# Edge-sum split into bf16 parts, final state stores, startup load order and matmul warm-up in a raw-synchronised GNN kernel

A Trainium2 kernel in raw Bass, reviewed for correctness before it was run.

## The reference

~~~python
import numpy as np
import jax
import jax.numpy as jnp
def _softmax(x, axis=-1):
    return jax.nn.softmax(x, axis=axis)
def _gelu(x):
    return jax.nn.gelu(x, approximate=True)
def _silu(x):
    return jax.nn.silu(x)
def _sigmoid(x):
    return jax.nn.sigmoid(x)
def _layernorm(x, axis=-1, eps=1e-05):
    m = jnp.mean(x, axis=axis, keepdims=True)
    v = jnp.var(x, axis=axis, keepdims=True)
    return (x - m) / jnp.sqrt(v + eps)
def _scatter_add(tgt, idx, src, axis=0):
    return tgt.at[idx].add(src)
def _segment_sum(src, seg, n):
    return jax.ops.segment_sum(src, seg, n)
kernel_name = 'mk_gnn_resnorm_d2_gnn_r8_7746ac'
def setup_inputs(seed: int=0):
    np.random.seed(seed)
    _w = jnp.asarray
    def _rec_inputs():
        import jax
        import jax.numpy as jnp
        _gk = jax.random.key(seed)
        x = -0.0002117 + 1 * jax.random.normal(jax.random.fold_in(_gk, 1), (12500, 256), jnp.float32)
        src = jax.random.randint(jax.random.fold_in(_gk, 2), (200000,), 0, 12500, jnp.int32)
        dst = jax.random.randint(jax.random.fold_in(_gk, 3), (200000,), 0, 12500, jnp.int32)
        _o = jnp.argsort(dst, stable=True)
        src = src[_o]
        dst = dst[_o]
        return (x, src, dst)
    x, src, dst = _rec_inputs()
    def _L0_gnn_setup():
        import jax, jax.numpy as jnp
        import numpy as np
        N, D_DIM, K, R = (12500, 256, 4, 16)
        E_RAND = 200000
        ETA, LAM, C = (0.5, 0.1, 0.5)
        key = jax.random.key(seed)
        k1, k2, k3, k4 = jax.random.split(key, 4)
        Z = jax.random.normal(k1, (N, D_DIM), jnp.float32)
        U = jax.random.normal(k2, (K, D_DIM, R), jnp.float32) / np.float32(np.sqrt(D_DIM))
        Dmat = jax.random.normal(k3, (D_DIM, D_DIM), jnp.float32) / np.float32(np.sqrt(D_DIM))
        head_w = jnp.ones((K,), jnp.float32) / K
        rnd = jax.random.randint(k4, (2, E_RAND), 0, N)
        loops = jnp.stack([jnp.arange(N), jnp.arange(N)])
        edge_index = jnp.concatenate([rnd, loops], axis=1)
        return {'Z': Z, 'U': U, 'Dmat': Dmat, 'head_w': head_w, 'edge_index': edge_index}
    _L0_gnn_all = _L0_gnn_setup()
    _L0_gnn_in = {k: v for k, v in _L0_gnn_all.items() if k in ('U', 'Dmat', 'head_w')}
    del _L0_gnn_all
    def _L1_gnn_setup():
        import jax, jax.numpy as jnp
        import numpy as np
        N, IN_CH, HEADS, OUT_CH, E = (6250, 256, 4, 64, 100000)
        key = jax.random.key(seed)
        k1, k2, k3, k4, k5 = jax.random.split(key, 5)
        x = jax.random.normal(k1, (N, IN_CH), dtype=jnp.float32)
        edge_index = jax.random.randint(k2, (2, E), 0, N, dtype=jnp.int64)
        bw = float(np.sqrt(6.0 / (IN_CH + HEADS * OUT_CH)))
        ba = float(np.sqrt(6.0 / (HEADS + OUT_CH)))
        weight = jax.random.uniform(k3, (IN_CH, HEADS * OUT_CH), jnp.float32, -bw, bw)
        attn_l = jax.random.uniform(k4, (HEADS, OUT_CH), jnp.float32, -ba, ba)
        attn_r = jax.random.uniform(k5, (HEADS, OUT_CH), jnp.float32, -ba, ba)
        return {'x': x, 'edge_index': edge_index, 'weight': weight, 'attn_l': attn_l, 'attn_r': attn_r}
    _L1_gnn_all = _L1_gnn_setup()
    _L1_gnn_in = {k: v for k, v in _L1_gnn_all.items() if k in ('weight', 'attn_l', 'attn_r')}
    del _L1_gnn_all
    return {'x': x, 'src': src, 'dst': dst, 'L0_gnn_U': _L0_gnn_in['U'], 'L0_gnn_Dmat': _L0_gnn_in['Dmat'], 'L0_gnn_head_w': _L0_gnn_in['head_w'], 'L1_gnn_weight': _L1_gnn_in['weight'], 'L1_gnn_attn_l': _L1_gnn_in['attn_l'], 'L1_gnn_attn_r': _L1_gnn_in['attn_r']}
def reference(x, src, dst, L0_gnn_U, L0_gnn_Dmat, L0_gnn_head_w, L1_gnn_weight, L1_gnn_attn_l, L1_gnn_attn_r):
    import jax
    import jax.numpy as jnp
    def _L0_gnn_ref(Z, U, Dmat, head_w, edge_index):
        import jax, jax.numpy as jnp
        import numpy as np
        N, D_DIM, K, R = (12500, 256, 4, 16)
        E_RAND = 200000
        ETA, LAM, C = (0.5, 0.1, 0.5)
        src, dst = (edge_index[0], edge_index[1])
        scale = np.float32(np.sqrt(R))
        ZU = jnp.einsum('nd,kdr->knr', Z, U)
        zs = ZU[:, src, :]
        zd = ZU[:, dst, :]
        logits = (zs * zd).sum(-1) / scale
        seg_max = jax.vmap(lambda l: jax.ops.segment_max(l, dst, num_segments=N))(logits)
        exp_l = jnp.exp(logits - seg_max[:, dst])
        seg_sum = jax.vmap(lambda e: jax.ops.segment_sum(e, dst, num_segments=N))(exp_l)
        alpha = exp_l / (seg_sum[:, dst] + 1e-16)
        weighted = alpha[..., None] * zs
        agg = jax.vmap(lambda w_: jax.ops.segment_sum(w_, dst, num_segments=N))(weighted)
        w = jax.nn.softmax(head_w)
        ssa = jnp.einsum('k,knr,kdr->nd', w, agg, U)
        Z_half = (1.0 - C) * Z + C * ssa
        DZ = Z_half @ Dmat.T
        residual = Z_half - DZ @ Dmat
        grad_step = Z_half + ETA * (residual @ Dmat)
        return jax.nn.relu(grad_step - ETA * LAM)
    def _L1_gnn_ref(x, edge_index, weight, attn_l, attn_r):
        import jax, jax.numpy as jnp
        import numpy as np
        N, IN_CH, HEADS, OUT_CH, E = (6250, 256, 4, 64, 100000)
        heads, out_ch = attn_l.shape
        n = x.shape[0]
        xt = jnp.matmul(x, weight).reshape(-1, heads, out_ch)
        row, col = (edge_index[0], edge_index[1])
        alpha_l = jnp.einsum('ehd,hd->eh', xt[row], attn_l)
        alpha_r = jnp.einsum('ehd,hd->eh', xt[col], attn_r)
        alpha = jax.nn.softmax(jax.nn.leaky_relu(alpha_l + alpha_r, 0.01), axis=1)
        tmp = jnp.einsum('nh,nhd->nd', alpha[:n], xt[col[:n]])
        out = jnp.broadcast_to(tmp[:, None, :], (n, heads, out_ch))
        return out.reshape(n, heads * out_ch)
    edge_index = jnp.stack([src, dst])
    x = _layernorm(x + _L0_gnn_ref(x, L0_gnn_U, L0_gnn_Dmat, L0_gnn_head_w, edge_index), axis=-1)
    x = _layernorm(x + _L1_gnn_ref(x, edge_index, L1_gnn_weight, L1_gnn_attn_l, L1_gnn_attn_r), axis=-1)
    return x
_drawn_inputs = setup_inputs
def setup_inputs(seed=0):
    import zlib
    import numpy as np
    out = dict(_drawn_inputs(seed))
    spreads = {'L0_gnn_head_w': (0.25, 0.6)}
    factors = {'L0_gnn_U': 2.913}
    for name, (base, spread) in spreads.items():
        noise = np.random.default_rng([zlib.crc32(name.encode()), seed]).standard_normal(out[name].shape)
        drawn = base * np.exp(spread * noise) if base else spread * noise
        out[name] = jnp.asarray(drawn.astype(out[name].dtype))
    for name, factor in factors.items():
        out[name] = (out[name] * factor).astype(out[name].dtype)
    return out
~~~

## The kernel before

This version passed the check below.

Parts that the change does not touch are left out, as marked.

~~~python
from contextlib import ExitStack
import numpy as np
import concourse.bass as bass
from concourse import mybir
from concourse.alu_op_type import AluOpType as ALU
F32 = mybir.dt.float32
I32 = mybir.dt.int32
BF16 = mybir.dt.bfloat16
ACT = mybir.ActivationFunctionType
AX_X = mybir.AxisListType.X
P = 128
N = 12500
E = 200000
D = 256
DC = D // P
K, R = 4, 16
KR = K * R
H, O = 4, 64
HO = H * O
NT = -(-N // P)
ET = -(-E // P)
LASTN = N - (NT - 1) * P
B = 32
S = -(-(ET + NT) // P) * P
SG = S // P
NB = S // B
REAL = ET + NT - 1
G = 8
NG = B // G
RING = 4 * G
EG = -(-ET // G)
LAST_EG = ET - (EG - 1) * G
Q = 4
NSPARE = 4
ZP = 3
AW = KR + K
XW = HO + H
WW = XW + H
NEG = -1e30
PAD = P * (NT + 2)
ETA, LAM, EPS = 0.5, 0.1, 1e-5
T7 = 7
NG7 = NT // T7
HALVES = ((0, 4), (4, T7))
YT = 2
NY = NT // YT
ADDED_BY_PE = (0, 2, 4, 6)
YB = 4
ROOM = NT * D + 64
GB = 4
WARM = 64
XB = 6
L1_GROUPS = tuple((n, n + 7) for n in range(0, NT - 14, 7)) + ((NT - 14, NT - 10), (NT - 10, NT - 6), (NT - 6, NT - 3), (NT - 3, NT))
NL1 = len(L1_GROUPS)
CH = 6
SCAN_PARTS = tuple((c, min(c + CH, AW)) for c in range(0, AW, CH))
assert NT % YT == 0 and NY == NB - 3 and G == 2 * Q
assert NG7 // 2 == 7 and NT % (2 * T7) == 0 and S % (2 * B) == 0 and ET + NT <= S and E % P in (0, 64)
def spread(ap, axis, n):
    shape = list(ap.shape)
    shape[axis] = n
    return ap.broadcast_to(shape)
class Count:
    def __init__(self):
        self.base, self.n, self.i, self.per = 0, 0, None, 0
    def loop(self, i, per):
        self.base, self.n, self.i, self.per = self.base + self.n, 0, i, per
    def end(self, trips):
        assert self.n == self.per, (self.n, self.per)
# ... lines 70 to 73 left out
def program(nc, x, xT, src_rows, dst_rows, u, dmat, head_w, weight, attn_l, attn_r, out):
    ctx = ExitStack()
    with ctx:
        def sb(name, shape, dt=F32):
            return ctx.enter_context(nc.sbuf_tensor(name, shape, dt))
        def sem(name):
            return ctx.enter_context(nc.semaphore(name))
        reset_rows = nc.dram_tensor("reset_rows", (S, P), F32).ap()
        z_table = nc.dram_tensor("z_table", (NT * P, KR), F32).ap()
        xmz_table = nc.dram_tensor("xmz_table", (NT * P, D), F32).ap()
        x1_table = nc.dram_tensor("x1_table", (NT * P, D), F32).ap()
# ... lines 85 to 118 left out
        walk = xto_flat[:, S:2 * S].rearrange("p (g n) -> p g n", n=P)
        walk_i = xto_flat[:, S:2 * S].bitcast(I32)
        walk_j = xto_flat[:, 2 * S:2 * S + NB * NG].bitcast(I32)
        zs_flat = zs.rearrange("p h j c -> p (h j c)")
        dst_step = zs_flat[:, 0:S].bitcast(I32).rearrange("p (g e) -> p g e", e=P)
        src_all = zs_flat[:, S:2 * S].bitcast(I32).rearrange("p (g e) -> p g e", e=P)
        wparts = xto_flat[:, 0:B * ZP * AW // 2].bitcast(BF16).rearrange("p (j s c) -> p j s c", s=ZP, c=AW)
        sslot = sb("sslot", [P, S], I32)
        tspace = sb("tspace", [P, S], I32)
        trow = tspace[0:1, :]
        arow = tspace[32:33, :]
        irow = tspace[64:65, :]
        urow = tspace[96:97, :]
# ... lines 132 to 217 left out
        psum = [ctx.enter_context(nc.psum_tensor(f"bank{i}", [P, 512], F32)) for i in range(8)]
# ... lines 219 to 247 left out
        ends_ready, ends_row = sem("ends_ready"), sem("ends_row")
        carry_ready, carry_col = sem("carry_ready"), sem("carry_col")
        heads_ready, heads_row = sem("heads_ready"), sem("heads_row")
        back_ready, back_col = sem("back_ready"), sem("back_col")
        x_ready, e_ready, ratio_ready, et_ready = sem("x_ready"), sem("e_ready"), sem("ratio_ready"), sem("et_ready")
        z_parts, scale_ready = sem("z_parts"), sem("scale_ready")
        weighted, hi_ready, rest_ready, mid_ready, parts_ready = (
            sem("weighted"), sem("hi_ready"), sem("rest_ready"), sem("mid_ready"), sem("parts_ready"))
        sums_ps, sums_copied, keep_ready, scan_done, state_stored = (
            sem("sums_ps"), sem("sums_copied"), sem("keep_ready"), sem("scan_done"), sem("state_stored"))
        keeprow_ready = sem("keeprow_ready")
        last_stored = [sem(f"last_stored{i}") for i in range(2)]
        resets_in = [sem(f"resets_in{h}") for h in range(2)]
        xe_in = [sem(f"xe_in{i}") for i in range(2)]
        xmz_ps, xmz_copied, xmz_out = sem("xmz_ps"), sem("xmz_copied"), sem("xmz_out")
        xmz_in = [sem(f"xmz_in{i}") for i in range(XB)]
        x2_in = [sem(f"x2_in{i}") for i in range(NG7)]
        rec_ready, agn_ready, aT_ps, aT_ready, y_ps, y_summed, y_added = (
# ... lines 266 to 274 left out
        FULL = E // P
        HALF = E - FULL * P
        G12 = (SG - 1) * P
        def rows_of(table, t, n):
            return table[bass.ds(t * P, n * P), :].rearrange("(t p) c -> p t c", p=P)
        def summed_by_dve(n):
            return sum(t % T7 not in ADDED_BY_PE for t in range(n + 1))
        def by_pool(u):
            return u % NSPARE == NSPARE - 1
        block = ctx.enter_context(nc.Block())
        @block.sync
        def _(sp):
            sp.dma_start(dst_sb[:, :, :], dst_rows.rearrange("(g p) e -> p g e", p=P)).then_inc(edges_in, 16)
            sp.dma_start(src_all, src_rows.rearrange("(g p) e -> p g e", p=P)).then_inc(src_in, 16)
            for c in range(DC):
                sp.dma_start(ur[:, c, :, :], u[:, c * P:(c + 1) * P, :].rearrange("k p r -> p k r")).then_inc(u_in, 16)
            def load_xT(g):
                sp.dma_start(xq[g % 4], xT[:, :, g * T7 * P:(g + 1) * T7 * P].rearrange("c p n -> p c n")).then_inc(x_in[g % 4], 16)
            for g in range(4):
                load_xT(g)
            sp.dma_start(dm[:, :, :], dmat.rearrange("(c p) d -> p c d", p=P)).then_inc(weights_in, 16)
            sp.dma_start(wx[:, :, 0:HO], weight.rearrange("(c p) d -> p c d", p=P)).then_inc(weights_in, 16)
            sp.dma_start(attn[0:1, 0:HO], attn_r.rearrange("(a h) o -> a (h o)", a=1)).then_inc(weights_in, 16)
            sp.dma_start(attn[0:1, HO:2 * HO], attn_l.rearrange("(a h) o -> a (h o)", a=1)).then_inc(weights_in, 16)
            sp.dma_start(hw[0:1, 0, :], head_w.rearrange("(a h) -> a h", a=1)).then_inc(weights_in, 16)
            for g in range(NG7):
                if g + 4 < NG7:
                    sp.wait_ge(zf_ps, g + 1)
                    load_xT(g + 4)
                sp.wait_ge(zf_copied, g + 1)
                sp.dma_start(rows_of(z_table, g * T7, T7), zf[:, g * T7:(g + 1) * T7, :]).then_inc(z_out[g // T7], 16)
            def landed(h, g, uses):
                sp.wait_ge(gathered[h][g], 16 * G * uses)
                sp.nop(nofuse=True).then_inc(copied, 1)
            def copy_steps(b, h, g, uses):
                start = type(b) is int and b < 2
                if not start:
                    sp.wait_ge(parts_ready, NG * (b - 2) + g + 1)
                _, slots = nc.values_load_multi_w_load_instructions(
                    irow[0:1, bass.ds(b * B + g * G, G)], engines=[mybir.EngineType.SP], min_val=0, max_val=RING - 1,
                    skip_runtime_bounds_check_because="the vector engine has made them numbers of slots")
                if start and b == 0 and g == 0:
                    sp.wait_ge(tiles_in[0], 16 * G)
                else:
# ... lines 319 to 342 left out
            def load_tiles(n, h):
                sp.dma_start(xe[:, h, :, :], xT[:, :, bass.ds(n * YT * P, YT * P)].rearrange("c p n -> p c n")).then_inc(xe_in[h], 16)
            def turn(b, h, uses, store, load):
                for g in range(2):
# ... lines 347 to 377 left out
            for g in range(4):
                load_rows(g)
            sp.wait_ge(xmz_out, 16 * NY)
            sp.wait_ge(sums_ps, (B // Q) * NB)
            for g in range(2):
                load_xmz(g)
            sp.wait_ge(parts_ready, NG * NB)
            for g in range(6, 8):
                load_rows(g)
            sp.wait_ge(scan_done, NB)
            for g in range(2, 4):
                load_xmz(g)
            sp.wait_ge(state_stored, B * (NB - 1))
            for g in (4, 5, *range(8, NG7)):
                load_rows(g)
            sp.wait_ge(last_stored[0], B - B // NSPARE)
            sp.wait_ge(last_stored[1], B // NSPARE)
            for g in range(4, XB):
                load_xmz(g)
            for g in range(NG7):
                if g + XB < NG7:
                    sp.wait_ge(y_added, (g + 1) * T7)
                    load_xmz(g + XB)
                sp.wait_ge(x1_ready, (g + 1) * T7)
# ... lines 402 to 411 left out
        def _(pool):
# ... lines 413 to 415 left out
            for g in range(SG):
                pool.indirect_dma_start(dst_step[:, g, :], None, dst_rows,
                                        bass.IndirectOffsetOnAxis(ap=istep_i[:, g:g + 1], axis=0)).then_inc(dst_gathered, 16)
            nc.gpsimd.iota(arow, [[0, S // NSPARE], [1, NSPARE]], base=NT + 1, channel_multiplier=0).then_inc(iotas, 1)
            pool.wait_ge(idx_ready, 1)
            for i in range(2):
                pool.wait_ge(z_out[i], 16 * T7)
            for q in range(EG):
# ... lines 424 to 427 left out
                if q >= 4:
                    pool.wait_ge(copied, pool.value_load(frees[0:1, q - 4:q - 3], min_val=1, max_val=NB * NG))
                    nc.gpsimd.nop(nofuse=True)
                for e in range(q * G, min((q + 1) * G, ET)):
                    pool.indirect_dma_start(ring[:, e % RING, :], None, z_table,
                                            bass.IndirectOffsetOnAxis(ap=sslot[:, e:e + 1], axis=0)).then_inc(tiles_in[q % 2], 16)
            b = NB - 2
            pool.wait_ge(scan_done, b + 1)
            pool.wait_ge(state_stored, B * b)
            for g in range(NG):
                _, tiles = nc.values_load_multi_w_load_instructions(
                    arow[0:1, b * B + g * G:b * B + (g + 1) * G], engines=[mybir.EngineType.Pool], min_val=0, max_val=NT + NSPARE,
                    skip_runtime_bounds_check_because="the vector engine has clamped the node tile")
                for u in range(g * G, (g + 1) * G):
                    if u >= NSPARE:
                        pool.wait_ge(state_stored, B * b + u - NSPARE + 1)
                    nc.gpsimd.tensor_copy(acc[:, bass.ds(tiles[u % G], 1), :].rearrange("p a c -> p (a c)"), state_a[:, :, 1 + u]
                                          ).then_inc(state_stored, 1)
            b = NB - 1
            for g in range(NG):
                _, tiles = nc.values_load_multi_w_load_instructions(
                    arow[0:1, b * B + g * G:b * B + (g + 1) * G], engines=[mybir.EngineType.Pool], min_val=0, max_val=NT + NSPARE,
                    skip_runtime_bounds_check_because="the vector engine has clamped the node tile")
                if g == 0:
                    pool.wait_ge(scan_done, b + 1)
                    pool.wait_ge(state_stored, B * b)
                for u in range(g * G, (g + 1) * G):
                    if by_pool(u):
                        if u >= NSPARE:
                            pool.wait_ge(last_stored[1], u // NSPARE)
                        nc.gpsimd.tensor_copy(acc[:, bass.ds(tiles[u % G], 1), :].rearrange("p a c -> p (a c)"), state[:, :, 1 + u]
                                              ).then_inc(last_stored[1], 1)
            for g in range(NG7):
                pool.wait_ge(rec_ready, 1 if g < 2 else 2)
                a = acc[:, g * T7:(g + 1) * T7, 0:KR].rearrange("p t (k r) -> p t k r", r=R)
                nc.gpsimd.tensor_tensor(a, a, spread(rec[:, g * T7:(g + 1) * T7, :].rearrange("p t (k a) -> p t k a", a=1), 3, R),
                                        ALU.mult).then_inc(agn_ready, 1)
            pool.wait_ge(table_out, 16 * NG7)
            for n in range(NT):
                h, t = n // T7 % 2, n % T7
                if n >= 2 * T7:
                    pool.wait_ge(gT_ps, n - 2 * T7 + 1)
                pool.indirect_dma_start(xin[:, h, t, :], None, x1_table,
                                        bass.IndirectOffsetOnAxis(ap=src1[:, n:n + 1], axis=0)).then_inc(rows_in[h][t], 16)
                pool.indirect_dma_start(xTb[:, h, t, :], None, x1_table,
                                        bass.IndirectOffsetOnAxis(ap=dst1[:, n:n + 1], axis=0)).then_inc(rows_in[h][t], 16)
        @block.vector
        def _(dve):
            vn = Count()
            PERIOD_STEPS = 3 + 9 + 3
            V = nc.vector
# ... lines 479 to 494 left out
            V.tensor_scalar(pno[:, 1:2], stepno[:, 0:1], 1.0, None, ALU.add)
            V.tensor_scalar(pno[:, 2:3], stepno[:, 0:1], float(P - 1), None, ALU.subtract).then_inc(v_step, 1)
            dve.wait_ge(v_step, vn.next())
            V.tensor_scalar(ident[:, :], iota_row[:, :], pno[:, 0:1], None, ALU.is_equal)
# ... lines 499 to 522 left out
            dve.wait_ge(v_step, vn.next())
            V.tensor_tensor(istep[:, :], istep[:, :], psum[5][:, P:P + SG], ALU.subtract).then_inc(v_step, 1)
            dve.wait_ge(v_step, vn.next())
            V.tensor_tensor(istep[:, :], istep[:, :], psum[5][:, 0:SG], ALU.add).then_inc(v_step, 1)
            dve.wait_ge(v_step, vn.next())
            V.tensor_copy(istep_i[:, :], istep[:, :]).then_inc(walk_ready, 1)
            V.tensor_tensor(tstep[:, :], stepno[:, :], istep[:, :], ALU.subtract).then_inc(v_step, 1)
            dve.wait_ge(v_step, vn.next())
            V.tensor_scalar(tstep[:, :], tstep[:, :], float(NT), None, ALU.min).then_inc(v_step, 1)
# ... lines 532 to 539 left out
            def z_remainder(s, half):
# ... lines 541 to 547 left out
                last.then_inc(z_rest, 1)
            dve.wait_ge(src_in, 16)
            V.tensor_copy(srcf[:, :, :], src_all[:, :, :]).then_inc(srcf_ready, 1)
            V.tensor_copy(walk[:, :, 0:64], spread(tstep[:, :].rearrange("p (g a) -> p g a", a=1), 2, 64))
            V.tensor_copy(walk[:, :, 64:96], spread(istep[:, :].rearrange("p (g a) -> p g a", a=1), 2, 32))
# ... lines 553 to 664 left out
            dve.wait_ge(prep_ps, 3)
            V.tensor_copy(w3[:, :], psum[4][0:KR, 0:D]).then_inc(prep_read, 1)
            dve.wait_ge(tab_read, 8)
            dve.wait_ge(resets_out, 16)
# ... lines 669 to 674 left out
            def copy_indices(b, h):
                V.tensor_copy(didx[:, h, :], dslot[:, bass.ds(b * B, B)]).then_inc(v_step, 1)
                dve.wait_ge(v_step, vn.next())
            def make_onehot(b, h, g, reused):
                if reused and g == 0:
                    dve.wait_ge(sums_ps, (b - 1) * (B // Q))
                for j in range(g * G, (g + 1) * G):
                    last = V.tensor_scalar(onehot[:, h, j, :], iota_b[:, :], didx[:, h, j:j + 1], None, ALU.is_equal)
# ... lines 683 to 699 left out
            def begin_scan(b):
# ... lines 701 to 707 left out
                dve.wait_ge(sums_copied, (b + 1) * (B // Q))
            def scan_parts(to, parts):
                for c0, c1 in parts:
                    part_done = V.tensor_tensor_scan(to[:, c0:c1, :].rearrange("p c j -> p (c j)"), same_row[:, 0:(c1 - c0) * (B + 1)],
                                                     sums[:, c0:c1, :].rearrange("p c j -> p (c j)"), 0.0, ALU.mult, ALU.add)
                return part_done
            def end_scan(b, frm):
                dve.wait_ge(scan_done, b + 1)
                V.tensor_copy(sums[:, :, 0], frm[:, :, B]).then_inc(v_step, 1)
                dve.wait_ge(v_step, vn.next())
            def scan_steps(b, first):
                begin_scan(b)
                if not first:
                    dve.wait_ge(state_stored, B * b)
                scan_parts(state, SCAN_PARTS).then_inc(scan_done, 1)
                end_scan(b, state)
            def period(b, h, uses, reused=True, more=True):
# ... lines 725 to 727 left out
                def next_onehot(g):
# ... lines 729 to 735 left out
                    if g == NG - 1:
                        part_done.then_inc(scan_done, 1)
                        end_scan(b - 1, state_a)
                for g in range(NG):
# ... lines 740 to 781 left out
                dve.wait_ge(v_step, vn.next())
                V.tensor_tensor(xexp, mid_ps[:, 0:P], rev, ALU.subtract).then_inc(x_ready, 1)
                if not first and more:
                    scan_steps(b - 1, type(b) is int and b == 1)
                dve.wait_ge(et_ready, b + 1)
                V.tensor_copy(zs[:, h, :, KR:AW], mid_ps[:, 0:P].rearrange("p (j k) -> p j k", k=K)).then_inc(weights_read, 1)
                dve.wait_ge(weights_read, b + 1)
                for g in range(NG):
                    z = zs[:, h, g * G:(g + 1) * G, 0:KR].rearrange("p j (k r) -> p j k r", r=R)
                    w = spread(mid_ps[:, g * G * K:(g + 1) * G * K].rearrange("p (j k a) -> p j k a", k=K, a=1), 3, R)
                    V.tensor_tensor(z, z, w, ALU.mult).then_inc(weighted, 1)
                dve.wait_ge(scale_ready, b + 1)
                V.tensor_scalar(fac[:, :], row_ps[:, 386:386 + K], 1.0, first_col[:, h:h + 1], ALU.subtract, ALU.mult).then_inc(v_step, 1)
                dve.wait_ge(v_step, vn.next())
                for s, rounded, left in ((0, hi_ready, rest_ready), (1, mid_ready, parts_ready)):
                    for g in range(NG):
                        js = slice(g * G, (g + 1) * G)
                        dve.wait_ge(rounded, NG * b + g + 1)
                        V.tensor_tensor(zs[:, h, js, :] if s == 0 else wparts[:, js, ZP - 1, :], zs[:, h, js, :], wparts[:, js, s, :],
                                        ALU.subtract).then_inc(left, 1)
            copy_indices(0, 0)
            for g in range(NG):
                make_onehot(0, 0, g, False)
            period(0, 0, 1, reused=False)
            period(1, 1, 1)
            with nc.vector.Fori(1, NB // 2 - 1) as i:
# ... lines 808 to 810 left out
                vn.end(NB // 2 - 2)
            period(NB - 2, 0, NB // 2)
            period(NB - 1, 1, NB // 2, more=False)
            begin_scan(NB - 1)
            dve.wait_ge(state_stored, B * (NB - 2))
            scan_parts(state, SCAN_PARTS).then_inc(scan_done, 1)
            dve.wait_ge(last_stored[0], B - B // NSPARE)
            dve.wait_ge(last_stored[1], B // NSPARE)
            dve.wait_ge(xmz_out, 16 * NY)
            for t0, t1 in ((0, 2 * T7), (2 * T7, NT)):
                V.tensor_scalar(rec[:, t0:t1, :], acc[:, t0:t1, KR:AW], 1e-16, None, ALU.add).then_inc(v_step, 1)
                dve.wait_ge(v_step, vn.next())
                V.reciprocal(rec[:, t0:t1, :], rec[:, t0:t1, :]).then_inc(rec_ready, 1)
            def inverse_variance(h, m, ready):
                V.tensor_scalar(rstd[:, h, 0:m, 2], mv[:, h, 0:m, 1], EPS, None, ALU.add).then_inc(v_step, 1)
# ... lines 826 to 837 left out
            for k in range(NT + 6):
                if k < NT:
                    g, t = k // T7, k % T7
                    if t == 0:
                        dve.wait_ge(x2_in[g], 16 if g < NG7 - 1 else 32)
                        dve.wait_ge(xmz_in[g % XB], 16 * (g // XB + 1))
                    dve.wait_ge(y_ps, k + 1)
# ... lines 845 to 874 left out
            def attend_group(g, n0, n1):
# ... lines 876 to 878 left out
                dve.wait_ge(xt1_copied, n1)
                V.scalar_tensor_tensor(z, xto[:, h, 0:m, HO:XW], 0.01, xto[:, h, 0:m, HO:XW], ALU.mult, ALU.max).then_inc(v_step, 1)
                dve.wait_ge(v_step, vn.next())
                V.tensor_reduce(lmax[:, 0:m, 0:1], z, AX_X, ALU.max).then_inc(v_step, 1)
                dve.wait_ge(v_step, vn.next())
                V.tensor_tensor(z, z, spread(lmax[:, 0:m, 0:1], 2, H), ALU.subtract).then_inc(lg_ready, 1)
                if g >= 1:
                    norm_bias(1 - h, L1_GROUPS[g - 1][1] - L1_GROUPS[g - 1][0], g - 1, rstd2_ready, nb2_ready)
# ... lines 887 to 918 left out
                inverse_variance(h, m, var2_ready)
            dve.wait_ge(table_out, 16 * NG7)
            for g, (n0, n1) in enumerate(L1_GROUPS):
                attend_group(g, n0, n1)
# ... lines 923 to 925 left out
        def _(pe):
            T = nc.tensor
            def steps_of(b, g):
# ... lines 929 to 931 left out
                return tiles
            def project_group(g):
                pe.wait_ge(x_in[g % 4], 16 * (g // 4 + 1))
                if g >= 4:
# ... lines 936 to 943 left out
                last.then_inc(zf_ps, 1)
            def count_ends():
                pe.wait_ge(ends_made, 1)
                for g in range(SG):
                    last = T.matmul(psum[4][:, 0:SG], ulo[:, g, :], uhi[:, g, :], start=(g == 0), stop=(g == SG - 1))
                last.then_inc(ends_ps, 1)
                pe.wait_ge(ends_read, 1)
                T.matmul(psum[5][:, 0:SG], below_b[:, :], ends_b[:, :], start=True, stop=True)
                T.matmul(psum[5][:, P:P + SG], ones_b[:, :], ends_b[:, :], start=True, stop=True).then_inc(count_ps, 1)
            def transpose_table(table):
                for g in range(SG):
                    last = T.transpose(psum[4 + g // 4][:, (g % 4) * P:(g % 4 + 1) * P], table[:, g, :], ident[:, :])
                last.then_inc(tab_ps, 1)
            def keep_busy(n):
                for _ in range(n):
                    T.matmul(psum[7][:, 0:P], ones_b[:, :], ones_b[:, :], start=True, stop=True)
            pe.wait_ge(ones_set, 1)
            keep_busy(WARM)
            pe.wait_ge(consts, 1)
            keep_busy(WARM)
            count_ends()
            keep_busy(WARM // 4)
            pe.wait_ge(u_in, 16 * DC)
            for g in range(2):
                project_group(g)
            pe.wait_ge(srcf_ready, 1)
            transpose_table(srcf)
            for g in range(2, 4):
                project_group(g)
            pe.wait_ge(rows_made, 1)
            pe.wait_ge(tab_read, 1)
# ... lines 975 to 991 left out
            T.transpose(psum[4][:, 0:P], okrow[:, 0, :], ident[:, :]).then_inc(tab_ps, 1)
            pe.wait_ge(weights_in, 16 * 5)
            pe.wait_ge(tab_read, 8)
            T.matmul(psum[7][:, :], ones[0:1, :], attn[0:1, :], start=True, stop=True)
# ... lines 996 to 998 left out
            pe.wait_ge(prep_read, 2)
            T.matmul(psum[5][:, 0:K], ones[0:1, :], hw[0:1, 1, :], start=True, stop=True).then_inc(prep_ps, 1)
            pe.wait_ge(prep_read, 3)
            for a in range(DC):
# ... lines 1003 to 1027 left out
            def add_up(b, h, q0, q1):
                for q in range(q0, q1):
                    if q >= 2 or not (type(b) is int and b == 0):
                        pe.wait_ge(sums_copied, (B // Q) * b + q - 1)
                    if q % 2 == 0:
                        pe.wait_ge(parts_ready, NG * b + q // 2 + 1)
                    for u in range(q * Q, (q + 1) * Q):
                        for s in range(ZP):
                            last = T.matmul(sum_ps[q % 2][:, (u % Q) * AW:(u % Q + 1) * AW], onehot[:, h, u, :], wparts[:, u, s, :],
                                            start=(s == 0), stop=(s == ZP - 1))
                    last.then_inc(sums_ps, 1)
            def period(b, h, xe_uses=None, more=True, dense=True):
                def next_transposes(g):
                    if more:
                        transpose_onehots(b + 1, 1 - h, g)
# ... lines 1043 to 1097 left out
            def transpose_sums(g):
# ... lines 1099 to 1102 left out
                for t in range(T7):
                    last = T.transpose(psum[t // 4][0:KR, (t % 4) * P:(t % 4 + 1) * P], acc[:, g * T7 + t, 0:KR], ident[:, :])
                    if t in (3, T7 - 1):
                        last.then_inc(aT_ps, 1)
            pe.wait_ge(scan_done, NB)
            keep_busy(WARM)
            transpose_sums(0)
            transpose_sums(1)
            for n in range(NT):
                g, t = n // T7, n % T7
                if n >= YB:
                    if (n - YB) % T7 in ADDED_BY_PE:
                        pe.wait_ge(y_added, n - YB + 1)
                    else:
# ... lines 1117 to 1120 left out
                last = T.matmul(psum[2 + n % YB][:, 0:D], aT[g % 2][:, t * P:(t + 1) * P], w3[:, :], start=True, stop=not by_pe)
                if by_pe:
                    if t == ADDED_BY_PE[0]:
                        pe.wait_ge(xmz_in[g % XB], 16 * (g // XB + 1))
                    last = T.matmul(psum[2 + n % YB][:, 0:D], ident[:, :], xmz_buf[g % XB][:, t, :], start=False, stop=True)
                last.then_inc(y_ps, 1)
                if t == 0 and 1 <= g < NG7 - 1:
                    transpose_sums(g + 1)
            def transpose_rows(n):
                h, t = n // T7 % 2, n % T7
                pe.wait_ge(rows_in[h][t], 32 * (n // (2 * T7) + 1))
                if n >= GB:
                    pe.wait_ge(gT_ready, n - GB + 1)
# ... lines 1134 to 1153 left out
        def _(act):
            A = nc.scalar
            def copy_z(g):
                act.wait_ge(zf_ps, g + 1)
                A.activation(zf[:, g * T7:(g + 1) * T7, :].rearrange("p t c -> p (t c)"), psum[g % 4][:, 0:T7 * KR], ACT.Copy).then_inc(zf_copied, 1)
            def z_part(s, half):
                ts = slice(half * NT // 2, (half + 1) * NT // 2)
                if s == 1:
                    act.wait_ge(z_rest, 2 * half + 1)
                else:
                    act.wait_ge(zf_copied, (half + 1) * T7)
                A.activation(z3[:, ts, s, :], zf[:, ts, :], ACT.Copy).then_inc(z_parts, 1)
            for g in range(8):
                copy_z(g)
# ... lines 1168 to 1175 left out
            act.wait_ge(prep_read, 1)
            A.activation(hw[0:1, 2, :], hw[0:1, 1, :], ACT.Exp).then_inc(prep_exp, 1)
            def store_states(b, g):
                _, tiles = nc.values_load_multi_w_load_instructions(
                    arow[0:1, bass.ds(b * B + g * G, G)], engines=[mybir.EngineType.Activation], min_val=0, max_val=NT + NSPARE,
                    skip_runtime_bounds_check_because="the vector engine has clamped the node tile")
                if g == 0:
                    act.wait_ge(scan_done, b + 1)
                    if not (type(b) is int and b == 0):
                        act.wait_ge(state_stored, B * b)
                for u in range(g * G, (g + 1) * G):
                    if u >= NSPARE:
                        act.wait_ge(state_stored, B * b + u - NSPARE + 1)
                    A.activation(acc[:, bass.ds(tiles[u % G], 1), :].rearrange("p a c -> p (a c)"), state[:, :, 1 + u], ACT.Copy
                                 ).then_inc(state_stored, 1)
            def copy_onehots(b, h, g):
                if not (type(b) is int and b == 0):
                    act.wait_ge(zd_ready, NG * (b - 1) + g + 1)
                act.wait_ge(oneT_ps, NG * b + g + 1)
                if g == 0:
                    A.activation(first_col[:, h:h + 1], tr_ps[0][:, 0:1], ACT.Copy)
                A.activation(onehotT[:, g * G:(g + 1) * G, :].rearrange("p j e -> p (j e)"), tr_ps[g % 2][:, :], ACT.Copy).then_inc(oneT_ready, 1)
            def copy_keeps(b):
                A.activation(same[:, :, 1:B + 1], spread(keep[:, bass.ds(b * B, B)].rearrange("p (a j) -> p a j", a=1), 1, CH),
                             ACT.Copy).then_inc(keep_ready, 1)
            def copy_sums(b, first):
                if not first:
                    act.wait_ge(scan_done, b)
                for q in range(B // Q):
                    act.wait_ge(sums_ps, (B // Q) * b + q + 1)
                    A.activation(sums[:, :, 1 + q * Q:1 + (q + 1) * Q].rearrange("p c j -> p j c"),
                                 sum_ps[q % 2][:, 0:Q * AW].rearrange("p (j c) -> p j c", c=AW), ACT.Copy).then_inc(sums_copied, 1)
                    if q == B // Q - 2:
                        copy_keeps(b)
            def period(b, h, more=True, dense=True):
# ... lines 1211 to 1226 left out
                    copy_onehots(b + 1, 1 - h, 3)
                if dense:
                    act.wait_ge(xmz_ps, b)
                    if not (type(b) is int and b == 1):
                        act.wait_ge(xmz_out, 16 * (b - 1))
                    A.activation(xmz, zd_ps[1][:, :], ACT.Copy, bias=-ETA * LAM).then_inc(xmz_copied, 1)
                if not first:
                    act.wait_ge(sums_ps, (B // Q) * b)
                for s, made, rounded in ((0, weighted, hi_ready), (1, rest_ready, mid_ready)):
                    for g in range(NG):
                        js = slice(g * G, (g + 1) * G)
                        act.wait_ge(made, NG * b + g + 1)
                        A.activation(wparts[:, js, s, :], zs[:, h, js, :], ACT.Copy).then_inc(rounded, 1)
                copy_sums(b, first)
                if not first and more:
                    store_states(b - 1, 0)
                    store_states(b - 1, 1)
            act.wait_ge(tab_read, 8)
            for g in range(NG):
# ... lines 1246 to 1254 left out
            for g in range(NG):
                _, tiles = nc.values_load_multi_w_load_instructions(
                    arow[0:1, b * B + g * G:b * B + (g + 1) * G], engines=[mybir.EngineType.Activation], min_val=0, max_val=NT + NSPARE,
                    skip_runtime_bounds_check_because="the vector engine has clamped the node tile")
                if g == 0:
                    act.wait_ge(scan_done, b + 1)
                    act.wait_ge(state_stored, B * b)
                for u in range(g * G, (g + 1) * G):
                    if not by_pool(u):
                        if n >= NSPARE - 1:
                            act.wait_ge(last_stored[0], n - NSPARE + 2)
                        A.activation(acc[:, bass.ds(tiles[u % G], 1), :].rearrange("p a c -> p (a c)"), state[:, :, 1 + u], ACT.Copy
                                     ).then_inc(last_stored[0], 1)
                        n += 1
            def root(g, h, m, variance, ready):
                act.wait_ge(variance, g + 1)
                A.activation(rstd[:, h, 0:m, 0], rstd[:, h, 0:m, 2], ACT.Sqrt).then_inc(ready, 1)
            def copy_sums_T(g):
                if g >= 2:
                    act.wait_ge(y_ps, (g - 1) * T7)
                for q in range(2):
                    act.wait_ge(aT_ps, 2 * g + q + 1)
                    n = 4 if q == 0 else T7 - 4
                    A.activation(aT[g % 2][:, q * 4 * P:(q * 4 + n) * P], psum[q][0:KR, 0:n * P], ACT.Copy).then_inc(aT_ready, 1)
            def norm_row(n, h, t):
                return A.activation(x1[:, n, :], x1[:, n, :], ACT.Identity, bias=rstd[:, h, t, 1:2], scale=rstd[:, h, t, 0:1])
# ... lines 1281 to 1289 left out
            def copy_rows_T(n):
                act.wait_ge(gT_ps, n + 1)
                if n >= GB:
                    act.wait_ge(xt1_ps, n - GB + 1)
                A.activation(gT[:, n % GB, :], gT_bank[n % GB][:, :], ACT.Copy).then_inc(gT_ready, 1)
            def copy_xt(n, g, n0):
                act.wait_ge(xt1_ps, n + 1)
                if n == n0 and g >= 2:
                    act.wait_ge(xt_used, g - 1)
                A.activation(xto[:, g % 2, n - n0, 0:XW], psum[2 + n % YB][:, 0:XW], ACT.Copy).then_inc(xt1_copied, 1)
            def exp_logits(g, n0, n1):
                act.wait_ge(lg_ready, g + 1)
# ... lines 1302 to 1328 left out
_INS = ["x", "src", "dst", "L0_gnn_U", "L0_gnn_Dmat", "L0_gnn_head_w", "L1_gnn_weight", "L1_gnn_attn_l", "L1_gnn_attn_r"]
def kernel(**inputs):
    import concourse.bacc as bacc
    from concourse.bass_utils import run_bass_kernel_spmd
    nc = bacc.Bacc("TRN2", target_bir_lowering=False, num_devices=1)
    laid = {name: np.ascontiguousarray(inputs[name]) for name in _INS}
    x, src, dst = laid.pop("x"), laid.pop("src"), laid.pop("dst")
    laid = {"x": x, "xT": np.ascontiguousarray(np.pad(x, ((0, NT * P - N), (0, 0))).T.reshape(DC, P, NT * P)),
            "src_rows": np.pad(src, (0, S * P - E)).reshape(S, P),
            "dst_rows": np.pad(dst, (0, S * P - E), constant_values=PAD).reshape(S, P), **laid}
    arrays, args = {}, []
    for name, a in laid.items():
        arrays[f"in_{name}"] = a
        args.append(nc.dram_tensor(f"in_{name}", a.shape, mybir.dt.from_np(a.dtype), kind="ExternalInput").ap())
    out = nc.dram_tensor("out_0", (N, D), F32, kind="ExternalOutput").ap()
    program(nc, *args, out)
    r = run_bass_kernel_spmd(nc, [arrays], core_ids=[0])
    return r.results[0]["out_0"]
~~~

## The change

The weighted rows are split into three bf16 parts by taking the upper halves of the fp32 words in place, so the scalar engine no longer rounds copies and the vector engine does only two subtractions per group. The final block of scan states is shared among the scalar, vector and GpSimd engines. Startup loads are reordered so that the first projection begins sooner, with `U` laid out on the host for one DMA. Extra dummy matmuls keep the tensor engine busy across waits.

~~~diff
--- before.py
+++ after.py
@@ -59,8 +59,10 @@
 def spread(ap, axis, n):
     shape = list(ap.shape)
     shape[axis] = n
     return ap.broadcast_to(shape)
+def top(ap):
+    return ap.bitcast(BF16).rearrange("p j (c two) -> p j c two", two=2)[:, :, :, 1]
 class Count:
     def __init__(self):
         self.base, self.n, self.i, self.per = 0, 0, None, 0
     def loop(self, i, per):
@@ -121,9 +123,10 @@
         walk_j = xto_flat[:, 2 * S:2 * S + NB * NG].bitcast(I32)
         zs_flat = zs.rearrange("p h j c -> p (h j c)")
         dst_step = zs_flat[:, 0:S].bitcast(I32).rearrange("p (g e) -> p g e", e=P)
         src_all = zs_flat[:, S:2 * S].bitcast(I32).rearrange("p (g e) -> p g e", e=P)
-        wparts = xto_flat[:, 0:B * ZP * AW // 2].bitcast(BF16).rearrange("p (j s c) -> p j s c", s=ZP, c=AW)
+        rest = xto_flat[:, 0:B * AW].rearrange("p (j c) -> p j c", c=AW)
+        low = xto_flat[:, B * AW:B * AW + B * AW // 2].bitcast(BF16).rearrange("p (j c) -> p j c", c=AW)
         sslot = sb("sslot", [P, S], I32)
         tspace = sb("tspace", [P, S], I32)
         trow = tspace[0:1, :]
         arow = tspace[32:33, :]
@@ -250,14 +253,13 @@
         heads_ready, heads_row = sem("heads_ready"), sem("heads_row")
         back_ready, back_col = sem("back_ready"), sem("back_col")
         x_ready, e_ready, ratio_ready, et_ready = sem("x_ready"), sem("e_ready"), sem("ratio_ready"), sem("et_ready")
         z_parts, scale_ready = sem("z_parts"), sem("scale_ready")
-        weighted, hi_ready, rest_ready, mid_ready, parts_ready = (
-            sem("weighted"), sem("hi_ready"), sem("rest_ready"), sem("mid_ready"), sem("parts_ready"))
+        weighted, rest_ready, parts_ready = sem("weighted"), sem("rest_ready"), sem("parts_ready")
         sums_ps, sums_copied, keep_ready, scan_done, state_stored = (
             sem("sums_ps"), sem("sums_copied"), sem("keep_ready"), sem("scan_done"), sem("state_stored"))
         keeprow_ready = sem("keeprow_ready")
-        last_stored = [sem(f"last_stored{i}") for i in range(2)]
+        last_stored = [sem(f"last_stored{i}") for i in range(3)]
         resets_in = [sem(f"resets_in{h}") for h in range(2)]
         xe_in = [sem(f"xe_in{i}") for i in range(2)]
         xmz_ps, xmz_copied, xmz_out = sem("xmz_ps"), sem("xmz_copied"), sem("xmz_out")
         xmz_in = [sem(f"xmz_in{i}") for i in range(XB)]
@@ -278,39 +280,40 @@
         def rows_of(table, t, n):
             return table[bass.ds(t * P, n * P), :].rearrange("(t p) c -> p t c", p=P)
         def summed_by_dve(n):
             return sum(t % T7 not in ADDED_BY_PE for t in range(n + 1))
-        def by_pool(u):
-            return u % NSPARE == NSPARE - 1
+        def stored_by(u):
+            return (0, 2, 2, 1)[u % NSPARE]
         block = ctx.enter_context(nc.Block())
         @block.sync
         def _(sp):
             sp.dma_start(dst_sb[:, :, :], dst_rows.rearrange("(g p) e -> p g e", p=P)).then_inc(edges_in, 16)
-            sp.dma_start(src_all, src_rows.rearrange("(g p) e -> p g e", p=P)).then_inc(src_in, 16)
-            for c in range(DC):
-                sp.dma_start(ur[:, c, :, :], u[:, c * P:(c + 1) * P, :].rearrange("k p r -> p k r")).then_inc(u_in, 16)
+            sp.dma_start(ur[:, :, :, :].rearrange("p c k r -> p c (k r)"), u.rearrange("(c p) q -> p c q", p=P)).then_inc(u_in, 16)
             def load_xT(g):
                 sp.dma_start(xq[g % 4], xT[:, :, g * T7 * P:(g + 1) * T7 * P].rearrange("c p n -> p c n")).then_inc(x_in[g % 4], 16)
             for g in range(4):
                 load_xT(g)
-            sp.dma_start(dm[:, :, :], dmat.rearrange("(c p) d -> p c d", p=P)).then_inc(weights_in, 16)
-            sp.dma_start(wx[:, :, 0:HO], weight.rearrange("(c p) d -> p c d", p=P)).then_inc(weights_in, 16)
-            sp.dma_start(attn[0:1, 0:HO], attn_r.rearrange("(a h) o -> a (h o)", a=1)).then_inc(weights_in, 16)
-            sp.dma_start(attn[0:1, HO:2 * HO], attn_l.rearrange("(a h) o -> a (h o)", a=1)).then_inc(weights_in, 16)
-            sp.dma_start(hw[0:1, 0, :], head_w.rearrange("(a h) -> a h", a=1)).then_inc(weights_in, 16)
+                if g == 1:
+                    sp.dma_start(src_all, src_rows.rearrange("(g p) e -> p g e", p=P)).then_inc(src_in, 16)
             for g in range(NG7):
                 if g + 4 < NG7:
                     sp.wait_ge(zf_ps, g + 1)
                     load_xT(g + 4)
+                if g + 4 == NG7:
+                    sp.dma_start(dm[:, :, :], dmat.rearrange("(c p) d -> p c d", p=P)).then_inc(weights_in, 16)
+                    sp.dma_start(wx[:, :, 0:HO], weight.rearrange("(c p) d -> p c d", p=P)).then_inc(weights_in, 16)
+                    sp.dma_start(attn[0:1, 0:HO], attn_r.rearrange("(a h) o -> a (h o)", a=1)).then_inc(weights_in, 16)
+                    sp.dma_start(attn[0:1, HO:2 * HO], attn_l.rearrange("(a h) o -> a (h o)", a=1)).then_inc(weights_in, 16)
+                    sp.dma_start(hw[0:1, 0, :], head_w.rearrange("(a h) -> a h", a=1)).then_inc(weights_in, 16)
                 sp.wait_ge(zf_copied, g + 1)
                 sp.dma_start(rows_of(z_table, g * T7, T7), zf[:, g * T7:(g + 1) * T7, :]).then_inc(z_out[g // T7], 16)
             def landed(h, g, uses):
                 sp.wait_ge(gathered[h][g], 16 * G * uses)
                 sp.nop(nofuse=True).then_inc(copied, 1)
             def copy_steps(b, h, g, uses):
                 start = type(b) is int and b < 2
                 if not start:
-                    sp.wait_ge(parts_ready, NG * (b - 2) + g + 1)
+                    sp.wait_ge(sums_ps, (B // Q) * (b - 2) + (B // Q // NG) * (g + 1))
                 _, slots = nc.values_load_multi_w_load_instructions(
                     irow[0:1, bass.ds(b * B + g * G, G)], engines=[mybir.EngineType.SP], min_val=0, max_val=RING - 1,
                     skip_runtime_bounds_check_because="the vector engine has made them numbers of slots")
                 if start and b == 0 and g == 0:
@@ -380,19 +383,19 @@
             sp.wait_ge(xmz_out, 16 * NY)
             sp.wait_ge(sums_ps, (B // Q) * NB)
             for g in range(2):
                 load_xmz(g)
-            sp.wait_ge(parts_ready, NG * NB)
             for g in range(6, 8):
                 load_rows(g)
             sp.wait_ge(scan_done, NB)
             for g in range(2, 4):
                 load_xmz(g)
             sp.wait_ge(state_stored, B * (NB - 1))
             for g in (4, 5, *range(8, NG7)):
                 load_rows(g)
-            sp.wait_ge(last_stored[0], B - B // NSPARE)
+            sp.wait_ge(last_stored[0], B // NSPARE)
             sp.wait_ge(last_stored[1], B // NSPARE)
+            sp.wait_ge(last_stored[2], B // 2)
             for g in range(4, XB):
                 load_xmz(g)
             for g in range(NG7):
                 if g + XB < NG7:
@@ -451,9 +454,9 @@
                 if g == 0:
                     pool.wait_ge(scan_done, b + 1)
                     pool.wait_ge(state_stored, B * b)
                 for u in range(g * G, (g + 1) * G):
-                    if by_pool(u):
+                    if stored_by(u) == 1:
                         if u >= NSPARE:
                             pool.wait_ge(last_stored[1], u // NSPARE)
                         nc.gpsimd.tensor_copy(acc[:, bass.ds(tiles[u % G], 1), :].rearrange("p a c -> p (a c)"), state[:, :, 1 + u]
                                               ).then_inc(last_stored[1], 1)
@@ -785,21 +788,37 @@
                     scan_steps(b - 1, type(b) is int and b == 1)
                 dve.wait_ge(et_ready, b + 1)
                 V.tensor_copy(zs[:, h, :, KR:AW], mid_ps[:, 0:P].rearrange("p (j k) -> p j k", k=K)).then_inc(weights_read, 1)
                 dve.wait_ge(weights_read, b + 1)
-                for g in range(NG):
+                def weigh(g):
                     z = zs[:, h, g * G:(g + 1) * G, 0:KR].rearrange("p j (k r) -> p j k r", r=R)
                     w = spread(mid_ps[:, g * G * K:(g + 1) * G * K].rearrange("p (j k a) -> p j k a", k=K, a=1), 3, R)
                     V.tensor_tensor(z, z, w, ALU.mult).then_inc(weighted, 1)
+                def leave_rest(g):
+                    js = slice(g * G, (g + 1) * G)
+                    dve.wait_ge(weighted, NG * b + g + 1)
+                    V.tensor_tensor(rest[:, js, :], zs[:, h, js, :], top(zs[:, h, js, :]), ALU.subtract).then_inc(rest_ready, 1)
+                def leave_low(g):
+                    js = slice(g * G, (g + 1) * G)
+                    dve.wait_ge(rest_ready, NG * b + g + 1)
+                    V.tensor_tensor(low[:, js, :], rest[:, js, :], top(rest[:, js, :]), ALU.subtract).then_inc(parts_ready, 1)
+                weigh(0)
+                weigh(1)
+                if not first:
+                    dve.wait_ge(sums_ps, (B // Q) * b)
+                leave_rest(0)
+                weigh(2)
+                leave_rest(1)
+                leave_low(0)
+                weigh(3)
+                leave_rest(2)
+                leave_low(1)
+                leave_rest(3)
+                leave_low(2)
+                leave_low(3)
                 dve.wait_ge(scale_ready, b + 1)
                 V.tensor_scalar(fac[:, :], row_ps[:, 386:386 + K], 1.0, first_col[:, h:h + 1], ALU.subtract, ALU.mult).then_inc(v_step, 1)
                 dve.wait_ge(v_step, vn.next())
-                for s, rounded, left in ((0, hi_ready, rest_ready), (1, mid_ready, parts_ready)):
-                    for g in range(NG):
-                        js = slice(g * G, (g + 1) * G)
-                        dve.wait_ge(rounded, NG * b + g + 1)
-                        V.tensor_tensor(zs[:, h, js, :] if s == 0 else wparts[:, js, ZP - 1, :], zs[:, h, js, :], wparts[:, js, s, :],
-                                        ALU.subtract).then_inc(left, 1)
             copy_indices(0, 0)
             for g in range(NG):
                 make_onehot(0, 0, g, False)
             period(0, 0, 1, reused=False)
@@ -813,10 +832,26 @@
             period(NB - 1, 1, NB // 2, more=False)
             begin_scan(NB - 1)
             dve.wait_ge(state_stored, B * (NB - 2))
             scan_parts(state, SCAN_PARTS).then_inc(scan_done, 1)
-            dve.wait_ge(last_stored[0], B - B // NSPARE)
+            b, n = NB - 1, 0
+            for g in range(NG):
+                _, tiles = nc.values_load_multi_w_load_instructions(
+                    arow[0:1, b * B + g * G:b * B + (g + 1) * G], engines=[mybir.EngineType.DVE], min_val=0, max_val=NT + NSPARE,
+                    skip_runtime_bounds_check_because="this engine has clamped the node tile")
+                if g == 0:
+                    dve.wait_ge(scan_done, b + 1)
+                    dve.wait_ge(state_stored, B * b)
+                for u in range(g * G, (g + 1) * G):
+                    if stored_by(u) == 2:
+                        if n >= 2:
+                            dve.wait_ge(last_stored[2], n - 1)
+                        V.tensor_copy(acc[:, bass.ds(tiles[u % G], 1), :].rearrange("p a c -> p (a c)"), state[:, :, 1 + u]
+                                      ).then_inc(last_stored[2], 1)
+                        n += 1
+            dve.wait_ge(last_stored[0], B // NSPARE)
             dve.wait_ge(last_stored[1], B // NSPARE)
+            dve.wait_ge(last_stored[2], B // 2)
             dve.wait_ge(xmz_out, 16 * NY)
             for t0, t1 in ((0, 2 * T7), (2 * T7, NT)):
                 V.tensor_scalar(rec[:, t0:t1, :], acc[:, t0:t1, KR:AW], 1e-16, None, ALU.add).then_inc(v_step, 1)
                 dve.wait_ge(v_step, vn.next())
@@ -946,8 +981,9 @@
                 pe.wait_ge(ends_made, 1)
                 for g in range(SG):
                     last = T.matmul(psum[4][:, 0:SG], ulo[:, g, :], uhi[:, g, :], start=(g == 0), stop=(g == SG - 1))
                 last.then_inc(ends_ps, 1)
+                keep_busy(WARM // 8)
                 pe.wait_ge(ends_read, 1)
                 T.matmul(psum[5][:, 0:SG], below_b[:, :], ends_b[:, :], start=True, stop=True)
                 T.matmul(psum[5][:, P:P + SG], ones_b[:, :], ends_b[:, :], start=True, stop=True).then_inc(count_ps, 1)
             def transpose_table(table):
@@ -959,14 +995,14 @@
                     T.matmul(psum[7][:, 0:P], ones_b[:, :], ones_b[:, :], start=True, stop=True)
             pe.wait_ge(ones_set, 1)
             keep_busy(WARM)
             pe.wait_ge(consts, 1)
-            keep_busy(WARM)
+            keep_busy(WARM // 4)
+            pe.wait_ge(u_in, 16)
+            project_group(0)
             count_ends()
             keep_busy(WARM // 4)
-            pe.wait_ge(u_in, 16 * DC)
-            for g in range(2):
-                project_group(g)
+            project_group(1)
             pe.wait_ge(srcf_ready, 1)
             transpose_table(srcf)
             for g in range(2, 4):
                 project_group(g)
@@ -1030,11 +1066,13 @@
                     if q >= 2 or not (type(b) is int and b == 0):
                         pe.wait_ge(sums_copied, (B // Q) * b + q - 1)
                     if q % 2 == 0:
                         pe.wait_ge(parts_ready, NG * b + q // 2 + 1)
+                    js = slice(q * Q, (q + 1) * Q)
+                    parts = (top(zs[:, h, js, :]), top(rest[:, js, :]), low[:, js, :])
                     for u in range(q * Q, (q + 1) * Q):
                         for s in range(ZP):
-                            last = T.matmul(sum_ps[q % 2][:, (u % Q) * AW:(u % Q + 1) * AW], onehot[:, h, u, :], wparts[:, u, s, :],
+                            last = T.matmul(sum_ps[q % 2][:, (u % Q) * AW:(u % Q + 1) * AW], onehot[:, h, u, :], parts[s][:, u % Q, :],
                                             start=(s == 0), stop=(s == ZP - 1))
                     last.then_inc(sums_ps, 1)
             def period(b, h, xe_uses=None, more=True, dense=True):
                 def next_transposes(g):
@@ -1105,10 +1143,12 @@
                     if t in (3, T7 - 1):
                         last.then_inc(aT_ps, 1)
             pe.wait_ge(scan_done, NB)
             keep_busy(WARM)
+            pe.wait_ge(rec_ready, 1)
+            keep_busy(WARM // 4)
             transpose_sums(0)
-            transpose_sums(1)
+            keep_busy(WARM // 4)
             for n in range(NT):
                 g, t = n // T7, n % T7
                 if n >= YB:
                     if (n - YB) % T7 in ADDED_BY_PE:
@@ -1123,9 +1163,9 @@
                     if t == ADDED_BY_PE[0]:
                         pe.wait_ge(xmz_in[g % XB], 16 * (g // XB + 1))
                     last = T.matmul(psum[2 + n % YB][:, 0:D], ident[:, :], xmz_buf[g % XB][:, t, :], start=False, stop=True)
                 last.then_inc(y_ps, 1)
-                if t == 0 and 1 <= g < NG7 - 1:
+                if t == (1 if g == 0 else 0) and g < NG7 - 1:
                     transpose_sums(g + 1)
             def transpose_rows(n):
                 h, t = n // T7 % 2, n % T7
                 pe.wait_ge(rows_in[h][t], 32 * (n // (2 * T7) + 1))
@@ -1229,15 +1269,8 @@
                     act.wait_ge(xmz_ps, b)
                     if not (type(b) is int and b == 1):
                         act.wait_ge(xmz_out, 16 * (b - 1))
                     A.activation(xmz, zd_ps[1][:, :], ACT.Copy, bias=-ETA * LAM).then_inc(xmz_copied, 1)
-                if not first:
-                    act.wait_ge(sums_ps, (B // Q) * b)
-                for s, made, rounded in ((0, weighted, hi_ready), (1, rest_ready, mid_ready)):
-                    for g in range(NG):
-                        js = slice(g * G, (g + 1) * G)
-                        act.wait_ge(made, NG * b + g + 1)
-                        A.activation(wparts[:, js, s, :], zs[:, h, js, :], ACT.Copy).then_inc(rounded, 1)
                 copy_sums(b, first)
                 if not first and more:
                     store_states(b - 1, 0)
                     store_states(b - 1, 1)
@@ -1259,11 +1292,11 @@
                 if g == 0:
                     act.wait_ge(scan_done, b + 1)
                     act.wait_ge(state_stored, B * b)
                 for u in range(g * G, (g + 1) * G):
-                    if not by_pool(u):
-                        if n >= NSPARE - 1:
-                            act.wait_ge(last_stored[0], n - NSPARE + 2)
+                    if stored_by(u) == 0:
+                        if n >= 1:
+                            act.wait_ge(last_stored[0], n)
                         A.activation(acc[:, bass.ds(tiles[u % G], 1), :].rearrange("p a c -> p (a c)"), state[:, :, 1 + u], ACT.Copy
                                      ).then_inc(last_stored[0], 1)
                         n += 1
             def root(g, h, m, variance, ready):
@@ -1335,8 +1368,10 @@
     x, src, dst = laid.pop("x"), laid.pop("src"), laid.pop("dst")
     laid = {"x": x, "xT": np.ascontiguousarray(np.pad(x, ((0, NT * P - N), (0, 0))).T.reshape(DC, P, NT * P)),
             "src_rows": np.pad(src, (0, S * P - E)).reshape(S, P),
             "dst_rows": np.pad(dst, (0, S * P - E), constant_values=PAD).reshape(S, P), **laid}
+    heads = laid["L0_gnn_U"]
+    laid["L0_gnn_U"] = np.ascontiguousarray(heads.transpose(1, 0, 2).reshape(D, KR))
     arrays, args = {}, []
     for name, a in laid.items():
         arrays[f"in_{name}"] = a
         args.append(nc.dram_tensor(f"in_{name}", a.shape, mybir.dt.from_np(a.dtype), kind="ExternalInput").ap())
~~~

## The check

The check is the build for the chip, then a run in the instruction-level simulator with its race detector on. The run must end, and the outputs must be finite and agree with the reference within bounds. The ways it can end:

A. it passes
B. a data race: two accesses to the same memory (SBUF, PSUM or DRAM) that nothing orders, a PSUM bank conflict among them
C. a semaphore race: a wait that different increments can meet, or an increment or clear that is not ordered with a wait and can change what the wait sees
D. deadlock or hang: instructions wait on each other for ever, whether the build finds the cycle, the simulator stops, or the run times out
E. NaN or inf turns up in an output or on the way
F. wrong values: finite, but they differ from the reference by more than the check allows
G. a read of memory that was never written or still holds another tile's data, or an access out of bounds
H. the build refuses the kernel: no space, an operand or instruction that the hardware rules do not allow, or a check of the builder such as low-precision accumulation
I. the chip stops the program with an error

## The review, before the run

**Split numerics.** `top` picks bf16 element 1 of each fp32 word, which is the high half. `zs - top(zs)` is exact and leaves at most 16 significant bits. `rest - top(rest)` leaves at most 8, which bf16 holds. So top + top + low equals the fp32 value, and the one-hot sum in PSUM loses nothing new. Mixed fp32/bf16 inputs and a bf16 output were already used in the old subtraction.

**Space.** `rest` takes 32·68 = 2176 floats and `low` 1088, ending at 3264. That is exactly the extent of the old `wparts`, so the overlap with `walk` (1664 to 3328) is not new. Before its first write to `rest`, the vector engine has waited on `tab_read` 8, `et_ready` and the gathered rows.

**`zs` reuse.** The tensor engine now reads `zs` directly. SP's refill waits `sums_ps >= 8*(b-2) + 2*(g+1)`. Group g is q = 2g and 2g+1, so the count matches, and `parts_ready` before each matmul group covers the vector reads. The vector engine rewrites columns `KR:AW` in period b. In period b-1 it waited `sums_ps >= 8*(b-1)`, which covers the tensor reads of b-2.

**`rest` and `low` reuse.** Both are single buffers, guarded by `dve.wait_ge(sums_ps, (B // Q) * b)`. `begin_scan(b-1)` already waits for all copies of block b-1, so this adds no cycle. `weighted`, `rest_ready` and `parts_ready` each gain 4 per period, matching `NG*b+g+1`.

**SP waiting longer.** `sums_ps` of b-2 needs the scalar engine's `copy_sums(b-2)`. The old `parts_ready` of b-2 already needed that engine past its `xmz_out` wait in the same period. No new dependence on SP appears through the scalar engine's `xmz_out` wait.

**`fac` moved after the parts.** `parts_ready` no longer implies that `fac` has read `row_ps` and `first_col`.
- The next `first_col` write to that half waits `oneT_ps` for one-hots that the vector engine makes in the following period, after `fac` and its `v_step` wait.
- The next `row_ps` writes should need vector results of the next period.
- Sums go to `sum_ps`, apparently separate banks from `mid_ps` and `row_ps`.
- The scale matmul cannot wait on this block's parts, or the old order would have hung.

**Last block.** `stored_by` gives 8 scalar, 16 vector and 8 GpSimd stores, matching the waits 8, 16 and 8. Spare slots repeat every four steps:
- The scalar wait `n` covers u-4.
- The vector wait `n - 1` covers its store n-2, which is u-4.
- The GpSimd wait is unchanged.

All three engines wait `scan_done` NB and `state_stored` B·(NB-1). Steps 28 to 31 are padding. If 28 and 29 shared one clamped slot, the scalar and vector stores would race. The old scalar stores had no wait between those neighbours either, although the kernel orders same-engine rewrites elsewhere, so shared slots there are unlikely.

**Removed SP wait.** The dropped `parts_ready` wait before `load_rows(6)` is implied by `sums_ps >= 416`.

**Startup.** Host `U` becomes [d, k·16+r], matching `ur` as `p c (k r)`. One DMA gives `u_in` 16. The five weight loads go out at g = 10 and still total 80. The tensor engine's weight wait follows the table transposes and probably all projections. An early wait on `weights_in` in an unseen vector line could close a cycle through `copy_z` and SP. The later prep appears to go through `prep_ps`, so this is unlikely. `project_group(0)` uses bank 0, apart from the count banks 4 and 5 and warm-up bank 7.

**Transposed sums.** `transpose_sums(1)` now follows n = 1. Of the transposed sums, tiles 0 and 1 need only group 0's copy, and both are below `YB`. The scalar copy of group 1 waits on `aT_ps` 3 and 4, which still come. No tensor work that the vector engine needs before it raises `rec_ready` sits behind the added `rec_ready` wait.

**Build.** `keep_busy` is defined before `count_ends` is called. Semaphores fall by one. The stride-2 moving operand is element-aligned. The size-changing `bitcast` on a three-dimensional slice is new in form but has a contiguous last dimension.

Least trusted: the late weight loads against unseen waiters, then the moved `fac` read.

A 79%, B 7%, C 1%, D 5%, E 1%, F 3%, G 1%, H 3%, I 0%.

Forecast: A

## The result

The version passed the check. It also gave the right result on a Trainium2 chip.

## Why

The run shows that no race, hang or wrong value occurred. The order below is read from the printed lines. Some of the surrounding lines are left out.

**`zs` is now a matmul operand.** Before the change, `zs` was free once the vector engine had formed the last part. Now the tensor engine reads `top(zs[:, h, js, :])`, so `zs` stays live until the matmuls finish. SP's refill therefore waits `sums_ps, (B // Q) * (b - 2) + (B // Q // NG) * (g + 1)`, which is 8(b-2) + 2(g+1). Group g is q = 2g and 2g+1, and each q adds one to `sums_ps`, so the value means both have finished. The old `parts_ready` wait would not by itself have ordered the refill after those matmuls (not run).

**Write-to-read order into the matmul.** `parts_ready` is raised by `leave_low(g)`. That waited on `rest_ready`, and `leave_rest(g)` waited on `weighted`. Columns `KR:AW` are covered by the earlier `weights_read` wait. So the one wait `NG * b + q // 2 + 1` covers `zs`, `rest` and `low`. Each of the three semaphores gains four per period, and calls 0 to 3 are issued in increasing order.

**One `rest` and one `low` for all periods.** `dve.wait_ge(sums_ps, (B // Q) * b)` before `leave_rest(0)` holds back the overwrite until every edge-sum matmul of the earlier periods is done. The scalar engine used to make that wait. Dropping it together with the rounding copies would have removed the direct guard (not run). The two buffers end at 2176 + 1088 = 3264 floats, the same extent as the old `wparts`.

**Numbers.** `top` takes element 1 of each pair, the upper half of the fp32 word. The first subtraction is exact and leaves at most 16 significant bits. The second leaves at most 8, which bf16 holds. Element 0 would have fed the low halves to the matmul (not run). `zs` must also keep its value, and it does: the first subtraction now writes `rest`, where the old code wrote back into `zs`.

**More overlap than before.** `leave_low(0)` comes before `weigh(3)`, so the tensor engine may start q = 0 while the vector engine still reads `mid_ps` for group 3. The `fac` read of `row_ps` also comes after all the parts. This needs `sum_ps` to be in other banks, and it needs later tensor writes to `mid_ps` and `row_ps` to wait for vector results. Those lines are left out. The race detector reported nothing, and that decides for this run.

**Last block on three engines.** `stored_by` depends only on `u % NSPARE`. Scalar store n waits for n, vector store n for n - 1, and GpSimd for `u // NSPARE`, each of which covers step u - 4. Totals are 8, 16 and 8, as the later waits ask. The spare numbers are first made by `[[0, S // NSPARE], [1, NSPARE]]`, which repeats every four steps. As far as that pattern survives the lines left out, a spare slot from `NT + 1` to `NT + 4` belongs to one engine. Whether padding steps can share the clamped tile `NT` is not shown in the printed lines; the race detector reported nothing.

**Startup and tail.** `U` now arrives by one DMA and the tensor engine waits `u_in, 16`; a leftover 32 would never have been met (not run). The five weight loads go out at g = 10, after ten `zf_copied` counts. The run ended, so no wait on them closed a cycle. `transpose_sums(1)` now follows n = 1, and the first two tiles need only group 0.

**Not settled.** No run with a part left out is shown, so none of these guards has been proved necessary. Whether the version is faster is not shown either.

## On a chip

On the chip two engines in one PSUM bank and quadrant at once raise an error and can corrupt data, by the Trainium skill's PSUM page. The reported chip result was right, which closes correctness for that run; other inputs, and the speed, rest on nothing shown.

## The review in hindsight

The forecast of A was right. A central step was the `zs` reuse count: "SP's refill waits `sums_ps >= 8*(b-2) + 2*(g+1)`. Group g is q = 2g and 2g+1, so the count matches". It recognised that the matmul had become the last reader and checked the new wait against it.

Two places were left thinner than the code allowed. The review treated only the moved `fac` as newly overlapping with the tensor engine. The call order `leave_low(0)`, then `weigh(3)`, shows that the group 3 read of `mid_ps` can overlap the first sums as well. The remark on separate banks covers this case only in passing.

On the last block it said shared slots "are unlikely". The period of four in the `arow` iota, matched with `u % NSPARE` in `stored_by`, was a further argument for the spare numbers `NT + 1` to `NT + 4`. It does not reach a clamped tile of `NT`, and any later changes to `arow` are in lines left out.

## What to carry to other kernels

When a change removes a copy and lets a matmul read the source in place, the source's last reader may change. Check that each rewrite of the source waits for the completions of those matmuls, and of any other reader, with the exact number per group. When a loop is interleaved so that a "ready" count rises earlier, list everything the old order finished before that count, and check each item for an order of its own. When stores are shared out among engines, recount each engine's semaphore against its own stores and against every later wait.
